# A change to a kernel

A Trainium2 kernel in raw Bass. Each change is traced through the code before it is run; then its result is given, and at the end why.

## The kernel

This version passes the check below. Parts that the changes do not touch are left out, as marked.

~~~python
from contextlib import ExitStack
import concourse.bass as bass
from concourse import mybir
F32 = mybir.dt.float32
F32R = mybir.dt.float32r
I32 = mybir.dt.int32
AX = mybir.AxisListType
ALU = mybir.AluOpType
ACT = mybir.ActivationFunctionType
P = 128
D = 128
NB, SEQ = 4, 1024
TOK = NB * SEQ
TILE = 512
SUB = TILE // P
NT = TOK // TILE
# ... lines 17 to 22 left out
HEADS, HD = 16, 8
# ... lines 24 to 51 left out
SQUARES = ["Wu", "Wgate", "Wstate", "Wdt", "WC", "Wout", "rW", "kW", "vW", "gW", "oW"]
LORAS = "rkvgd"
SQ = {n: i for i, n in enumerate(SQUARES)}
LA = {"r": (0, 0), "k": (0, 1), "v": (1, 0), "g": (1, 1), "d": (2, 0)}
class Steps:
    def __init__(self, eng, sem, before, held=None):
        self.eng, self.sem, self.before, self.held, self.n = eng, sem, before, held, 0
    def step(self, ins):
        ins.then_inc(self.sem, 1)
        self.n += 1
    def settle(self):
        self.eng.wait_ge(self.sem, self.before + self.n)
    def settle_apart(self):
        self.settle()
        self.eng.sem_inc(self.held, 1)
class Layer:
# ... lines 68 to 70 left out
    def sb(self, name, shape, dt=F32):
        return self.ctx.enter_context(self.nc.sbuf_tensor(f"{self.name}_{name}", shape, dt))
    def bank(self, name):
        return self.ctx.enter_context(self.nc.psum_tensor(f"{self.name}_{name}", [P, TILE], F32))
# ... lines 75 to 78 left out
        self.nc.clear_and_free_semaphores(self.sems)
        self.nc.all_engine_barrier()
def row(ap):
    return ap.rearrange("(a n) -> a n", a=1)
def of_tile(x, t):
    return x[:, bass.ds(t * SUB, SUB), :]
def of_group(x, t, s):
    return x[:, bass.ds(t * SUB + s, 1), :].rearrange("p a d -> p (a d)")
def setup(nc, ins, x, res, ident, block_diag, slots_x, later):
# ... lines 88 to 93 stand in the diff
        raw_cols = raw_la[LORA:LORA + COLS, 2, :]
        banks = [L.bank(f"bank{k}") for k in range(8)]
        small_in = L.sem("small_in")
        vectors_in = L.sem("vectors_in")
        x_in = L.sem("x_in")
        bias_in = L.sem("bias_in")
        cleared = L.sem("cleared")
        ready = L.sem("ready")
        turned = L.sem("turned")
        emptied = L.sem("emptied")
        split = L.sem("split")
        misc = L.sem("misc")
        block = ctx.enter_context(nc.Block())
        squares = [(raw_sq[:, k, :], P, P) for k in range(len(SQUARES))]
        squares += [(raw_la[:, k, :] if k < 2 else raw_la[0:LORA + COLS, k, :], P if k < 2 else LORA + COLS, P) for k in range(3)]
        squares += [(raw_lb[:, k, :] if k < 2 else raw_lb[:, k, 0:LORA], P, P if k < 2 else LORA) for k in range(3)]
# ... lines 110 to 116 stand in the diff
            def small(dst, src):
                sp.dma_start(dst, src).then_inc(small_in, 16)
            sp.dma_start(x[:, :, :], ins["L0_attn_x"].rearrange("b (g p) d -> p (b g) d", p=P)).then_inc(x_in, 16)
            sp.wait_ge(cleared, 1)
            for r in (0, LO_ROW):
                sp.dma_start(raw_bias[r:r + 1, :], ins["L0_ffn_b2"].rearrange("(a e) f -> a (e f)", a=1)).then_inc(bias_in, 16)
            small(ident[:, :], ins["const_ident"])
            small(block_diag[:, :], ins["const_block"])
# ... lines 125 to 127 left out
            small(res["gate_bias"][:, :], row(ins["L0_ffn_gate_b"]).broadcast_to([P, E]))
            small(res["post_g"][:, :], row(ins["L0_ffn_ln_g"]).broadcast_to([P, D]))
            small(res["post_b"][:, :], row(ins["L0_ffn_ln_b"]).broadcast_to([P, D]))
            for c, n in ((COL_LNW, "L1_attn_ln_w"), (COL_LNB, "L1_attn_ln_b")):
                small(raw_cols[c:c + 1, :].rearrange("a (h j) -> a h j", j=HD),
                      ins[n].rearrange("(a b j) -> a b j", a=1, b=1).broadcast_to([1, HEADS, HD]))
            sp.wait_ge(ready, 1)
            sp.dma_start(slots_x.rearrange("(t p) d -> p t d", p=P), res["zeros"][:, :, :].broadcast_to([P, PLACES // P, D]))\
# ... lines 136 to 141 left out
        def _(pool):
# ... lines 143 to 152 left out
            pool.memset(res["sel"][:, :, :], 0.0).then_inc(misc, 1)
            pool.wait_ge(small_in, 16 * total_small)
# ... lines 155 to 157 left out
            for j in range(HD):
                pool.tensor_copy(res["sel"][:, j, :].rearrange("p (h j) -> p h j", j=HD)[:, :, j],
                                 block_diag[:, :].rearrange("p (h j) -> p h j", j=HD)[:, :, j]).then_inc(misc, 1)
            pool.tensor_scalar_mul(res["head_mean"][:, :], block_diag[:, :], 1.0 / HD).then_inc(misc, 1)
            pool.wait_ge(misc, 4 + HD)
            pool.tensor_tensor(res["head_centre"][:, :], ident[:, :], res["head_mean"][:, :], ALU.subtract).then_inc(misc, 1)
        @block.scalar
        def _(act):
            def extra(dst, src):
                act.dma_start(dst, src).then_inc(small_in, 16)
# ... lines 168 to 179 left out
            for k, (dst, (src, rows, cols)) in enumerate(zip(outs, squares)):
                act.wait_ge(turned, k + 1)
                act.copy(dst, banks[k % 8][0:cols, 0:rows]).then_inc(emptied, 1)
        @block.tensor
        def _(pe):
            pe.wait_ge(small_in, 16 * total_small)
            pe.wait_ge(vectors_in, 16 * (len(VECTORS) + 1))
            for k, (src, rows, cols) in enumerate(squares):
                if k >= 8:
                    pe.wait_ge(emptied, k - 7)
                pe.transpose(banks[k % 8][0:cols, 0:rows], src, ident[0:rows, 0:rows]).then_inc(turned, 1)
        @block.vector
        def _(dve):
            dve.memset(raw_bias[:, :], 0.0).then_inc(cleared, 1)
            dve.wait_ge(ready, 1)
            dve.tensor_copy(res["bias_ones"][:, :], res["ones"][0:LO_ROW + 1, :])
            dve.wait_ge(bias_in, 32)
            lo = slice(LO_ROW, LO_ROW + 1)
            dve.tensor_copy(res["bias"][:, :], raw_bias[:, :]).then_inc(split, 1)
            dve.wait_ge(split, 1)
# ... lines 200 to 210 stand in the diff
        banks = [L.bank(f"bank{k}") for k in range(8)]
        turned = L.sem("turned")
        emptied = [L.sem("emptied_even"), L.sem("emptied_odd")]
        jobs = []
        for half, raw in enumerate(("raw_s1", "raw_s3")):
            for k in range(0, E * FI // P, 4):
                e = slice(k * P // FI, (k + 4) * P // FI)
                jobs.append(([res[raw][:, k + j, :] for j in range(4)], res["s13"][:, e, half * FI:(half + 1) * FI]))
# ... lines 219 to 225 left out
        def _(pe):
            pe.wait_ge(swiglu_in, 48)
            for k, (srcs, _dst) in enumerate(jobs):
                if k >= 8:
                    pe.wait_ge(emptied[k % 2], (k - 8) // 2 + 1)
                for j, src in enumerate(srcs):
                    last = pe.transpose(banks[k % 8][:, j * P:(j + 1) * P], src, ident[:, :])
                last.then_inc(turned, 1)
        @block.scalar
        def _(act):
            for k in range(0, len(jobs), 2):
                dst = jobs[k][1]
                act.wait_ge(turned, k + 1)
                act.copy(dst, bank_as(k, dst)).then_inc(emptied[0], 1)
        @block.vector
        def _(dve):
            for k in range(1, len(jobs), 2):
                dst = jobs[k][1]
                dve.wait_ge(turned, k + 1)
                dve.tensor_copy(dst, bank_as(k, dst)).then_inc(emptied[1], 1)
def rates(nc, res):
    with ExitStack() as ctx:
        L = Layer(nc, ctx, "rates")
        t1 = L.sb("t1", [P, 1])
        t2 = L.sb("t2", [P, 1])
        t3 = L.sb("t3", [P, 1])
# ... lines 252 to 265 left out
        def _(dve):
            dve.wait_ge(acted, 3)
            dve.scalar_tensor_tensor(t1[:, :], a_log, 0.0, t3[:, :], ALU.max, ALU.add).then_inc(summed, 1)
            dve.wait_ge(summed, 1)
            dve.tensor_scalar(res["neg_rate"][:, :], t1[:, :], RATE_EPS, -1.0, ALU.add, ALU.mult).then_inc(summed, 1)
def mixture(nc, name, kind, x, res, ident, slots_x, slots_y, slots_zeroed=None, weights_in=None):
# ... lines 272 to 291 left out
    with ExitStack() as ctx:
        L = Layer(nc, ctx, name)
        xn = L.sb("xn", [P, GROUPS, D])
        st, mv = L.sb("st", [P, GROUPS, 6]), L.sb("mv", [P, GROUPS, 2])
        ve, rstd = L.sb("ve", [P, GROUPS]), L.sb("rstd", [P, GROUPS])
        each = lambda n, *shape: [L.sb(f"{n}{p}", [P] + [PART_GROUPS[p] if d is G else d for d in shape]) for p in range(PARTS)]
# ... lines 298 to 302 left out
        steps = [L.sb(f"steps{p}", [P, E, PART_GROUPS[p] + 1]) for p in range(PARTS)]
        ends = [L.sb(f"ends{p}", [P, E, PART_GROUPS[p] + 1]) for p in range(PARTS)]
# ... lines 305 to 308 left out
        index = [L.sb(f"index{p}", [P, TOP, PART_GROUPS[p]], I32) for p in range(PARTS)]
        xT = L.sb("xT", [P, XT, TILE])
        ended = L.sb("ended", [1, MOST_TILES, E])
        expert = L.sb("expert", [1, LAG + NTILES + BODY])
        packed = L.sb("packed", [1, 2, ITERS])
        words = L.sb("words", [1, ITERS], I32)
        xs = L.sb("xs", [P, 2 * BODY, D])
        xsT = [L.sb(f"xsT{k}", [P, SET, P]) for k in range(2)]
        weights = L.sb("weights", [P, BODY, WIDE if gelu else FF])
        hid = L.sb("hid", [P, RING, F])
        sil = None if gelu else L.sb("sil", [P, BANKS, F])
        ys = [L.sb(f"ys{k}", [P, SET, D]) for k in range(2)]
        st2, mv2, ve2, rstd2 = each("st2", G, 6), each("mv2", G, 2), each("ve2", G), each("rstd2", G)
        small, large = (L.sb(n, [P, TOP * g, D]) for n, g in (("back_small", PART_GROUPS[0]), ("back_large", PART_GROUPS[1])))
# ... lines 323 to 331 left out
        chain, held = L.sem("dve_chain"), L.sem("held")
# ... lines 333 to 346 left out
        out_ready, y_done = L.sem("out_ready"), L.sem("y_done")
# ... lines 348 to 376 left out
        def _(sp):
# ... lines 378 to 387 left out
            def body(i, needs=None, loads=True):
                experts = experts_of(i + 1)
                for j in range(BODY):
                    sp.wait_ge(used, i * BODY + (j + 1 + BANKS))
                    sp.sem_inc(held, 1)
# ... lines 393 to 396 left out
                if loads:
                    sp.wait_ge(turned, i * 2 + 2)
                    sp.wait_ge(loaded, i * 16 + 32)
                    sp.sem_inc(held, 1)
# ... lines 401 to 422 left out
        def _(pe):
            def turn_tokens(p, q):
# ... lines 425 to 430 left out
                for s in range(SUB):
                    last = pe.transpose(early[p][q][:, s * P:(s + 1) * P], xn[:, n * SUB + s, :], ident[:, :])
# ... lines 433 to 446 left out
            def turn_set(k, half, i, odd):
                pe.wait_ge(loaded, i * 16 + 16)
                pe.wait_ge(set_ready, k + 1)
                for j in range(SET):
                    last = pe.transpose(turn[:, j * P:(j + 1) * P], xs[:, odd * BODY + half * SET + j, :], ident[:, :])
# ... lines 452 to 461 left out
            def second_products(s, j, e):
                pe.wait_ge(hid_ready, s + (1 + BANKS))
                pe.wait_ge(y_done, s + 1)
# ... lines 465 to 521 left out
        def _(act):
            def copy_set(k, half):
                act.wait_ge(turned, k + 1)
                act.wait_ge(h_ready, k * SET + SET)
                act.copy(xsT[half][:, :, :], turn[:, 0:SET * P].rearrange("p (j d) -> p j d", j=SET)).then_inc(set_ready, 1)
# ... lines 527 to 536 left out
            def store(k, odd):
                act.wait_ge(y_done, k * SET + SET + 2)
# ... lines 539 to 546 left out
            def copy_tokens(p, q):
# ... lines 548 to 550 left out
                act.copy(xT[:, n % XT, :], early[p][q][:, :]).then_inc(xt_copied, 1)
# ... lines 552 to 593 left out
        def _(dve):
            ch = Steps(dve, chain, 0, held)
            def stats(p):
# ... lines 597 to 604 left out
                dve.tensor_scalar(group(ve, p), mv[:, GROUP0[p]:GROUP0[p + 1], 1], EPS, None, ALU.add).then_inc(var_ready, 1)
            def normalise(p):
                dve.wait_ge(rstd_ready, p + 1)
                for n in range(QUAD0[p], QUAD0[p + 1]):
                    for g in range(n * SUB, (n + 1) * SUB):
                        last = dve.tensor_scalar(xn[:, g, :], x[:, g, :], mv[:, g, 0:1], rstd[:, g:g + 1], ALU.subtract, ALU.mult)
                    last.then_inc(xn_ready, 1)
            def route(p):
                dve.wait_ge(xt_used, QUAD0[p + 1] + XT)
                lg_ps = counts[p][:, 0:CW[p]].rearrange("p (g e) -> p g e", e=E)
                if gelu:
                    ch.step(dve.tensor_tensor(lg[p][:, :, :], lg_ps, res["gate_bias"][:, :].rearrange("p (a e) -> p a e", a=1)
                                              .broadcast_to([P, PART_GROUPS[p], E]), ALU.add))
# ... lines 618 to 624 left out
                dve.tensor_tensor(diff[p][:, :], top[p][:, :, 1], top[p][:, :, 0], ALU.subtract).then_inc(diff_ready, 1)
# ... lines 626 to 632 left out
                ch.step(dve.tensor_tensor(first[p][:, :, :], lg[p][:, :, :], top[p][:, :, 0:1].broadcast_to([P, PART_GROUPS[p], E]), ALU.is_equal))
            def gates(p):
                dve.wait_ge(e2_ready, p + 1)
                ch.settle()
                ch.step(dve.tensor_tensor(weight[p][:, :, :], first[p][:, :, :],
                                          e2[p][:, :].rearrange("p (s a) -> p s a", a=1).broadcast_to([P, PART_GROUPS[p], E]), ALU.max))
                ch.step(dve.tensor_scalar(diff[p][:, :], e2[p][:, :], 1.0, None, ALU.add))
                ch.settle()
                ch.step(dve.tensor_tensor(first[p][:, :, :], weight[p][:, :, :], mask[p][:, :, :], ALU.mult))
                ch.step(dve.reciprocal(den[p][:, :], diff[p][:, :]))
                ch.settle()
                ch.step(dve.tensor_tensor(gate[p][:, :, :], first[p][:, :, :],
                                          den[p][:, :].rearrange("p (s a) -> p s a", a=1).broadcast_to([P, PART_GROUPS[p], E]), ALU.mult))
                ch.settle()
                for k in range(TOP):
                    ch.step(dve.tensor_tensor(picked[p][:, k, :, :], pos[p][:, :, :],
                                              place[p][:, k, :].rearrange("p (g a) -> p g a", a=1).broadcast_to([P, PART_GROUPS[p], E]), ALU.is_equal))
                ch.settle()
                for k in range(TOP):
                    ch.step(dve.tensor_tensor(picked[p][:, k, :, :], picked[p][:, k, :, :], gate[p][:, :, :], ALU.mult))
                ch.settle()
                dve.tensor_reduce(own[p][:, :, :], picked[p][:, :, :, :], AX.X, ALU.add).then_inc(gates_ready, 1)
            def places(p):
# ... lines 656 to 662 left out
                ch.step(dve.tensor_reduce(n, steps[p][:, :, 0:PART_GROUPS[p]], AX.X, ALU.add))
                ch.settle()
                ch.step(dve.tensor_scalar(t1, n, 1.0 / P, 0.5 - 0.5 / P, ALU.mult, ALU.add))
                ch.settle()
                ch.step(dve.tensor_scalar(t2, t1, ROUND, None, ALU.add))
                ch.settle()
                ch.step(dve.tensor_scalar(tiles, t2, -ROUND, None, ALU.add))
                ch.settle()
                ch.step(dve.scalar_tensor_tensor(steps[p][:, :, PART_GROUPS[p]], tiles, float(P), n, ALU.mult, ALU.subtract))
                ch.settle()
                ch.step(dve.tensor_tensor_scan(ends[p][:, :, :].rearrange("p e g -> p (e g)"),
                                               res["ones"][:, 0:1].broadcast_to([P, E * (PART_GROUPS[p] + 1)]),
                                               steps[p][:, :, :].rearrange("p e g -> p (e g)"), 0.0, ALU.mult, ALU.add))
                ch.settle()
                ch.step(dve.tensor_tensor(by_expert(pos[p][:, :, :]), ends[p][:, :, 0:PART_GROUPS[p]], steps[p][:, :, 0:PART_GROUPS[p]], ALU.subtract))
                ch.settle()
                ch.step(dve.scalar_tensor_tensor(taken[p][:, :, :], rank, float(TILE0[p] * P + 1), pos[p][:, :, :], ALU.add, ALU.add))
                ch.step(dve.tensor_scalar(free[p][:, :, :], mask[p][:, :, :], -float(2 ** 20), float(2 ** 20), ALU.mult, ALU.add))
                ch.settle()
                ch.step(dve.tensor_tensor(pos[p][:, :, :], taken[p][:, :, :], mask[p][:, :, :], ALU.mult))
                ch.settle()
                ch.step(dve.tensor_reduce(place[p][:, 1, :], pos[p][:, :, :], AX.X, ALU.max))
                ch.step(dve.tensor_tensor(free[p][:, :, :], free[p][:, :, :], pos[p][:, :, :], ALU.add))
                ch.settle()
                ch.step(dve.tensor_reduce(place[p][:, 0, :], free[p][:, :, :], AX.X, ALU.min))
                ch.settle()
                dve.tensor_scalar(index[p][:, :, :], place[p][:, :, :], -1.0, None, ALU.add).then_inc(index_ready, 1)
            def table(p):
                tiles = PART_TILES[p]
                ch.step(dve.tensor_tensor(ended[:, 0:tiles, :], res["tile_start"][:, 0:tiles].rearrange("p (t a) -> p t a", a=1)
                                          .broadcast_to([1, tiles, E]), ends[p][0:1, :, PART_GROUPS[p]:].rearrange("p e a -> p a e")
                                          .broadcast_to([1, tiles, E]), ALU.is_ge))
                ch.settle()
                tile_expert = expert[:, LAG + TILE0[p]:LAG + TILE0[p + 1]]
                ch.step(dve.tensor_reduce(tile_expert, ended[:, 0:tiles, :], AX.X, ALU.add))
# ... lines 698 to 703 left out
                for d in reversed(range(DIGITS - 1)):
                    to = packed[:, d % 2, lo:hi] if d else words[:, lo:hi]
                    ins = dve.scalar_tensor_tensor(to, so_far, float(E), digit(d), ALU.mult, ALU.add)
# ... lines 707 to 712 left out
            def multiply(s, j):
                dve.wait_ge(sil_ready, s + 1)
                dve.wait_ge(out_ready, s + 1)
                dve.tensor_tensor(hid[:, j % RING, :], sil[:, j, :], hb[j][:, FI:2 * FI], ALU.mult).then_inc(hid_ready, 1)
            def output(s, j, kk):
# ... lines 718 to 720 left out
                dve.tensor_copy(ys[j // SET][:, j % SET, :], ob[j % 2][:, 0:D]).then_inc(y_done, 1)
# ... lines 722 to 730 left out
            def combine(p, q):
# ... lines 732 to 735 left out
                for g in gs:
                    last = dve.scalar_tensor_tensor(y[0][:, g, :], y[1][:, g, :], own[p][:, 1, g:g + 1], y[0][:, g, :], ALU.mult, ALU.add)
# ... lines 738 to 740 left out
                if not gelu:
                    xt = x[:, GROUP0[p] + q * SUB:GROUP0[p] + (q + 1) * SUB, :]
                    dve.scalar_tensor_tensor(xt, y[0][:, wide, :], 0.5, xt, ALU.mult, ALU.add).then_inc(combined, 1)
            def norm(p, q):
# ... lines 745 to 757 left out
                dve.tensor_scalar(ve2[p][:, wide], mv2[p][:, wide, 1], EPS, None, ALU.add).then_inc(var2, 1)
            def finish(p, q):
# ... lines 760 to 764 left out
                for g in gs:
                    last = dve.tensor_scalar(y[1][:, g, :], y[0][:, g, :], mv2[p][:, g, 0:1], rstd2[p][:, g:g + 1], ALU.subtract, ALU.mult)
# ... lines 767 to 769 left out
                ch.step(dve.tensor_tensor(y[0][:, wide, :], y[1][:, wide, :], res["post_g"][:, :].rearrange("p (a d) -> p a d", a=1)
                                          .broadcast_to([P, SUB, D]), ALU.mult))
# ... lines 772 to 775 left out
                dve.tensor_tensor(xt, xt, y[0][:, wide, :], ALU.add).then_inc(combined, 1)
            dve.sem_inc(y_done, 2)
# ... lines 778 to 843 left out
        def _(pool):
# ... lines 845 to 856 left out
            def shift(p):
                xt = x[:, GROUP0[p]:GROUP0[p + 1], :]
                pool.tensor_tensor(xt, xt, res["post_b"][:, :].rearrange("p (a d) -> p a d", a=1).broadcast_to([P, PART_GROUPS[p], D]), ALU.add)\
# ... lines 860 to 914 left out
def state_space(nc, x, res, ident):
    STEPS_OF_TIME = SEQ // TILE
    col = lambda n: res["cols"][:, COL[n]:COL[n] + 1]
    w = lambda n: res["sqT"][:, SQ[n], :]
    with ExitStack() as ctx:
        L = Layer(nc, ctx, "ssm")
        per_batch = lambda n, shape=(P, TILE): [L.sb(f"{n}{b}", list(shape)) for b in range(NB)]
# ... lines 922 to 924 left out
        carry = per_batch("carry", (P, 1))
        st, mv, ve, rstd = per_batch("st", (P, SUB, 6)), per_batch("mv", (P, SUB, 2)), per_batch("ve", (P, SUB)), per_batch("rstd", (P, SUB))
        bank_a = [L.bank(f"bank_a{b}") for b in range(NB)]
        bank_b = [L.bank(f"bank_b{b}") for b in range(NB)]
        names = ("var_ready", "rstd_ready", "xn_ready", "xt_ps", "xt_ready", "ug_ready", "u_ready", "tanh_done", "sg_done",
                 "dt_ready", "bt_ready", "abs_done", "exp_done", "ln_done", "max_done", "dt_done", "decay_done",
                 "scan_done", "y_ready", "gated", "z_ready", "out_ready", "chain", "held")
        (var_ready, rstd_ready, xn_ready, xt_ps, xt_ready, ug_ready, u_ready, tanh_done, sg_done, dt_ready, bt_ready,
         abs_done, exp_done, ln_done, max_done, dt_done, decay_done, scan_done, y_ready, gated, z_ready, out_ready,
         chain, held) = (L.sem(n) for n in names)
        block = ctx.enter_context(nc.Block())
        @block.tensor
        def _(pe):
            with pe.Fori(0, STEPS_OF_TIME) as k:
                c = k * NB
                for b in range(NB):
                    pe.wait_ge(xn_ready, c + b + 1)
                    for s in range(SUB):
                        last = pe.transpose(bank_a[b][:, s * P:(s + 1) * P], xn[b][:, s, :], ident[:, :])
                    last.then_inc(xt_ps, 1)
                for b in range(NB):
                    pe.wait_ge(xt_ready, c + b + 1)
                    pe.matmul(bank_a[b][:, :], w("Wu"), xT[b][:, :], start=True, stop=True)
                    pe.matmul(bank_b[b][:, :], w("Wgate"), xT[b][:, :], start=True, stop=True).then_inc(ug_ready, 1)
                for b in range(NB):
                    pe.wait_ge(u_ready, c + b + 1)
                    pe.matmul(bank_a[b][:, :], w("Wdt"), u[b][:, :], start=True, stop=True).then_inc(dt_ready, 1)
                    pe.wait_ge(sg_done, c + b + 1)
                    pe.matmul(bank_b[b][:, :], w("Wstate"), u[b][:, :], start=True, stop=True).then_inc(bt_ready, 1)
                for b in range(NB):
                    pe.wait_ge(scan_done, c + b + 1)
                    pe.matmul(bank_a[b][:, :], w("WC"), h[b][:, :], start=True, stop=True).then_inc(y_ready, 1)
# ... lines 957 to 962 left out
        def _(act):
            with act.Fori(0, STEPS_OF_TIME) as k:
                c = k * NB
                for b in range(NB):
                    act.wait_ge(xt_ps, c + b + 1)
                    act.copy(xT[b][:, :], bank_a[b][:, :]).then_inc(xt_ready, 1)
                for b in range(NB):
                    act.wait_ge(ug_ready, c + b + 1)
                    act.copy(u[b][:, :], bank_a[b][:, :]).then_inc(u_ready, 1)
                    act.activation(sg[b][:, :], bank_b[b][:, :], ACT.Tanh, scale=0.5).then_inc(tanh_done, 1)
                for b in range(NB):
                    act.wait_ge(dt_ready, c + b + 1)
                    act.activation(ab[b][:, :], bank_a[b][:, :], ACT.Abs, bias=col("L0_attn_b_dt")).then_inc(abs_done, 1)
# ... lines 976 to 985 left out
        def _(dve):
            for b in range(NB):
                last = dve.memset(carry[b][:, :], 0.0)
            last.then_inc(chain, 1)
            CHAIN = 5 * NB
            with dve.Fori(0, STEPS_OF_TIME) as k:
                c = k * NB
                ch = Steps(dve, chain, k * CHAIN + 1, held)
# ... lines 994 to 1003 left out
                for b in range(NB):
                    dve.tensor_scalar(ve[b][:, :], mv[b][:, :, 1], EPS, None, ALU.add).then_inc(var_ready, 1)
                for b in range(NB):
                    dve.wait_ge(rstd_ready, c + b + 1)
                    for s in range(SUB):
                        last = dve.tensor_scalar(xn[b][:, s, :], of_group(x, k + b * STEPS_OF_TIME, s), mv[b][:, s, 0:1],
                                                 rstd[b][:, s:s + 1], ALU.subtract, ALU.mult)
                    last.then_inc(xn_ready, 1)
                for b in range(NB):
                    dve.wait_ge(tanh_done, c + b + 1)
                    dve.scalar_tensor_tensor(sg[b][:, :], sg[b][:, :], 1.0, bank_b[b][:, :], ALU.add, ALU.mult).then_inc(sg_done, 1)
                for b in range(NB):
                    dve.wait_ge(dt_ready, c + b + 1)
                    dve.wait_ge(abs_done, c + b + 1)
                    dve.tensor_scalar(dt[b][:, :], bank_a[b][:, :], col("L0_attn_b_dt"), 0.0, ALU.add, ALU.max).then_inc(max_done, 1)
                for b in range(NB):
                    dve.wait_ge(ln_done, c + b + 1)
                    dve.wait_ge(max_done, c + b + 1)
                    dve.tensor_tensor(dt[b][:, :], dt[b][:, :], ab[b][:, :], ALU.add).then_inc(dt_done, 1)
# ... lines 1023 to 1025 left out
                for b in range(NB):
                    dve.wait_ge(bt_ready, c + b + 1)
                    ch.settle()
                    ch.step(dve.scalar_tensor_tensor(nbt[b][:, :], dt[b][:, :], 1.0, bank_b[b][:, :], ALU.subtract, ALU.mult))
                for b in range(NB):
                    ch.settle()
                    dve.tensor_tensor_scan(h[b][:, :], dt[b][:, :], nbt[b][:, :], carry[b][:, 0:1], ALU.mult, ALU.subtract)\
                        .then_inc(scan_done, 1)
                for b in range(NB):
                    dve.wait_ge(scan_done, c + b + 1)
                    ch.step(dve.tensor_copy(carry[b][:, :], h[b][:, TILE - 1:TILE]))
                for b in range(NB):
                    dve.wait_ge(y_ready, c + b + 1)
                    dve.scalar_tensor_tensor(sg[b][:, :], bank_a[b][:, :], 0.5, sg[b][:, :], ALU.mult, ALU.mult).then_inc(gated, 1)
                for b in range(NB):
                    dve.wait_ge(gated, c + b + 1)
                    dve.scalar_tensor_tensor(sg[b][:, :], xT[b][:, :], col("L0_attn_D"), sg[b][:, :], ALU.mult, ALU.add)\
                        .then_inc(z_ready, 1)
                for b in range(NB):
                    dve.wait_ge(out_ready, c + b + 1)
                    xt = of_tile(x, k + b * STEPS_OF_TIME)
                    dve.tensor_tensor(xt, xt, bank_b[b][:, :].rearrange("p (s d) -> p s d", s=SUB), ALU.add)
                assert ch.n == CHAIN
# ... lines 1049 to 1054 left out
def receptance(nc, x, res, ident, block_diag):
    STEPS_OF_TIME = SEQ // TILE
    col = lambda n: res["cols"][:, COL[n]:COL[n] + 1]
    w = lambda n: res["sqT"][:, SQ[n], :]
    with ExitStack() as ctx:
        L = Layer(nc, ctx, "rwkv")
        per_batch = lambda n, shape=(P, TILE): [L.sb(f"{n}{b}", list(shape)) for b in range(NB)]
        xn = per_batch("xn", (P, SUB, D))
        xT = per_batch("xT", (P, TILE + 1))
        spare = lambda n: [res[n][:, :, :].rearrange("p a b -> p (a b)")[:, b * TILE:(b + 1) * TILE] for b in range(NB)]
        dx, lx = spare("raw_s1"), spare("raw_s3")
# ... lines 1066 to 1071 stand in the diff
        bank_b = [L.bank(f"bank_b{b}") for b in range(NB)]
        S = {}
# ... lines 1074 to 1080 stand in the diff
        NP = len(LORAS)
        mid = lambda b: xT[b][:, 1:TILE + 1]
        y = [xn[b][:, :, :].rearrange("p s d -> p (s d)") for b in range(NB)]
        T = lambda b, k: tw[b][:, k, 0:TILE]
        @block.tensor
        def _(pe):
            with pe.Fori(0, STEPS_OF_TIME) as k:
                c = k * NB
                for b in range(NB):
                    pe.wait_ge(S["xn_ready"], c + b + 1)
                    for s in range(SUB):
                        last = pe.transpose(bank_a[b][:, s * P:(s + 1) * P], xn[b][:, s, :], ident[:, :])
                    last.then_inc(S["xt_ps"], 1)
                for b in range(NB):
                    pe.wait_ge(S["lx_ready"], c + b + 1)
                    pe.matmul(bank_a[b][:, :], res["laT"][:, 0, :], lx[b][:, :], start=True, stop=True).then_inc(S["la_rk"], 1)
                    pe.matmul(bank_b[b][:, :], res["laT"][:, 1, :], lx[b][:, :], start=True, stop=True).then_inc(S["la_vg"], 1)
                for b in range(NB):
                    pe.wait_ge(S["tanh_rk"], c + b + 1)
                    pe.matmul(bank_a[b][0:LORA, :], res["laT"][:, 2, 0:LORA], lx[b][:, :], start=True, stop=True).then_inc(S["la_d"], 1)
                def expand(n, p):
                    pair, half = LA[p]
                    rows = slice(half * LORA, (half + 1) * LORA)
                    for b in range(NB):
# ... lines 1105 to 1108 left out
                        pe.matmul(bank_a[b][:, :], res["lbT"][rows, pair, :], tw[b][rows, pair, 0:TILE], start=True, stop=True)\
                            .then_inc(S["lb_ready"], 1)
                def project(n, p):
                    for b in range(NB):
# ... lines 1113 to 1115 left out
                        else:
                            pe.wait_ge(S["copied"], k * (3 * NB) + (n - 1) * NB + b + 1)
# ... lines 1118 to 1122 left out
                for b in range(NB):
                    pe.wait_ge(S["xin_ready"], k * (NP * NB) + 4 * NB + b + 1)
                    pe.matmul(bank_a[b][0:LORA, :], res["laT"][:, 2, 0:LORA], q["d"][b][:, :], start=True, stop=True).then_inc(S["la_d2"], 1)
                for b in range(NB):
                    pe.wait_ge(S["tanh_d2"], c + b + 1)
                    pe.wait_ge(S["sg_done"], c + b + 1)
                    pe.matmul(bank_b[b][:, :], res["lbT"][0:LORA, 2, :], tw[b][0:LORA, 2, 0:TILE], start=True, stop=True).then_inc(S["lb_d2"], 1)
                for b in range(NB):
                    pe.wait_ge(S["ruk_done"], c + b + 1)
                    pe.matmul(bank_a[b][:, :], block_diag[:, :], lx[b][:, :], start=True, stop=True).then_inc(S["bonus_ps"], 1)
                def values(j):
# ... lines 1134 to 1142 stand in the diff
                        pe.matmul(bank_b[b][:, :], res["sel"][:, j, :], T(b, 2), start=j == 0, stop=j == HD - 1).then_inc(S["sum_done"], 1)
                for j in range(HD):
                    values(j)
                    if j >= 1:
                        head_sums(j - 1)
                head_sums(HD - 1)
                for b in range(NB):
                    pe.wait_ge(S["y_done"], c + b + 1)
                    pe.matmul(bank_a[b][:, :], res["head_centre"][:, :], y[b], start=True, stop=True).then_inc(S["centred"], 1)
                for b in range(NB):
                    pe.wait_ge(S["squared"], c + b + 1)
                    pe.matmul(bank_b[b][:, :], res["head_mean"][:, :], lx[b][:, :], start=True, stop=True).then_inc(S["var_ps"], 1)
# ... lines 1155 to 1160 left out
        def _(act):
            for b in range(NB):
                last = act.activation(xT[b][:, TILE:TILE + 1], ident[:, 0:1], ACT.Copy, scale=0.0)
            last.then_inc(S["acts"], 1)
            act.wait_ge(S["acts"], 1)
            with act.Fori(0, STEPS_OF_TIME) as k:
                c = k * NB
                for b in range(NB):
                    act.wait_ge(S["xt_ps"], c + b + 1)
                    act.copy(xT[b][:, 0:1], xT[b][:, TILE:TILE + 1]).then_inc(S["acts"], 1)
                for b in range(NB):
                    act.wait_ge(S["acts"], c + b + 2)
                    act.copy(mid(b), bank_a[b][:, :]).then_inc(S["xt_ready"], 1)
                for b in range(NB):
                    act.wait_ge(S["la_rk"], c + b + 1)
                    act.activation(T(b, 0), bank_a[b][:, :], ACT.Tanh).then_inc(S["tanh_rk"], 1)
                    act.wait_ge(S["la_vg"], c + b + 1)
                    act.activation(T(b, 1), bank_b[b][:, :], ACT.Tanh).then_inc(S["tanh_vg"], 1)
                for b in range(NB):
                    act.wait_ge(S["la_d"], c + b + 1)
                    act.activation(tw[b][0:LORA, 2, 0:TILE], bank_a[b][0:LORA, :], ACT.Tanh).then_inc(S["tanh_d"], 1)
                for n, p in enumerate("rkv"):
                    for b in range(NB):
# ... lines 1184 to 1189 stand in the diff
                    act.wait_ge(S["la_d2"], c + b + 1)
                    act.activation(tw[b][0:LORA, 2, 0:TILE], bank_a[b][0:LORA, :], ACT.Tanh).then_inc(S["tanh_d2"], 1)
                for b in range(NB):
                    act.wait_ge(S["lb_d2"], c + b + 1)
                    act.activation(q["d"][b][:, :], bank_b[b][:, :], ACT.Exp, bias=col("L1_attn_d_ll")).then_inc(S["exp1"], 1)
# ... lines 1195 to 1200 stand in the diff
                for b in range(NB):
                    act.wait_ge(S["var_ps"], c + b + 1)
                    act.activation(lx[b][:, :], bank_b[b][:, :], ACT.Ln, bias=res["eps"][:, 0:1]).then_inc(S["ln_done"], 1)
                for b in range(NB):
                    act.wait_ge(S["ln_done"], c + b + 1)
                    act.activation(lx[b][:, :], lx[b][:, :], ACT.Exp, scale=-0.5).then_inc(S["rs_done"], 1)
        @block.vector
# ... lines 1208 to 1218 stand in the diff
                    ch.step(last)
                ch.settle_apart()
                for b in range(NB):
                    for s in range(SUB):
                        last = dve.bn_aggr(mv[b][:, s, :], st[b][:, s, :])
                    ch.step(last)
                ch.settle()
                for b in range(NB):
                    dve.tensor_scalar(ve[b][:, :], mv[b][:, :, 1], EPS, None, ALU.add).then_inc(S["var_ready"], 1)
                for b in range(NB):
                    dve.wait_ge(S["rstd_ready"], c + b + 1)
                    for s in range(SUB):
                        last = dve.tensor_scalar(xn[b][:, s, :], of_group(x, k + b * STEPS_OF_TIME, s), mv[b][:, s, 0:1],
                                                 rstd[b][:, s:s + 1], ALU.subtract, ALU.mult)
                    last.then_inc(S["xn_ready"], 1)
                for b in range(NB):
                    dve.wait_ge(S["xt_ready"], c + b + 1)
                    dve.tensor_tensor(dx[b][:, :], xT[b][:, 0:TILE], mid(b), ALU.subtract).then_inc(S["dx_ready"], 1)
                for b in range(NB):
                    dve.wait_ge(S["dx_ready"], c + b + 1)
                    dve.scalar_tensor_tensor(lx[b][:, :], dx[b][:, :], col("L1_attn_xw"), mid(b), ALU.mult, ALU.add).then_inc(S["lx_ready"], 1)
                def mix(n, p):
                    for b in range(NB):
                        dve.wait_ge(S["lb_ready"], k * (NP * NB) + n * NB + b + 1)
                        dve.scalar_tensor_tensor(q[p][b][:, :], bank_a[b][:, :], col(f"L1_attn_{p}_ll"), dx[b][:, :], ALU.add, ALU.mult)\
                            .then_inc(S["scaled"], 1)
                for n, p in enumerate(LORAS):
                    mix(n, p)
                    if n == 4:
                        for b in range(NB):
                            dve.wait_ge(S["copied"], k * (3 * NB) + 2 * NB + b + 1)
# ... lines 1250 to 1255 stand in the diff
                    dve.wait_ge(S["bonus_ps"], c + b + 1)
                    dve.tensor_tensor(v[b][:, :], v[b][:, :], bank_a[b][:, :], ALU.mult).then_inc(S["bonus_done"], 1)
# ... lines 1258 to 1277 stand in the diff
                for b in range(NB):
                    dve.wait_ge(S["rs_done"], c + b + 1)
                    dve.tensor_tensor(y[b], bank_a[b][:, :], lx[b][:, :], ALU.mult).then_inc(S["normed"], 1)
                for b in range(NB):
                    dve.wait_ge(S["normed"], c + b + 1)
                    dve.tensor_scalar(y[b], y[b], res["cols"][:, COL_LNW:COL_LNW + 1], res["cols"][:, COL_LNB:COL_LNB + 1],
                                      ALU.mult, ALU.add).then_inc(S["shifted"], 1)
                for b in range(NB):
                    dve.wait_ge(S["shifted"], c + b + 1)
                    dve.scalar_tensor_tensor(y[b], q["g"][b][:, :], 0.5, y[b], ALU.mult, ALU.mult).then_inc(S["o_ready"], 1)
                for b in range(NB):
                    dve.wait_ge(S["out_ready"], c + b + 1)
                    xt = of_tile(x, k + b * STEPS_OF_TIME)
                    dve.tensor_tensor(xt, xt, bank_b[b][:, :].rearrange("p (s d) -> p s d", s=SUB), ALU.add)
                assert ch.n == CHAIN
        @block.gpsimd
        def _(pool):
            with pool.Fori(0, STEPS_OF_TIME) as k:
                for b in range(NB):
                    pool.wait_ge(S["var_ready"], k * NB + b + 1)
                    pool.tensor_tensor(rstd[b][:, :], ve[b][:, :], res["neg_half"][:, 0:SUB], ALU.pow).then_inc(S["rstd_ready"], 1)
                for n, p in enumerate(LORAS):
                    for b in range(NB):
                        pool.wait_ge(S["scaled"], k * (NP * NB) + n * NB + b + 1)
                        pool.tensor_tensor(q[p][b][:, :], q[p][b][:, :], mid(b), ALU.add).then_inc(S["xin_ready"], 1)
# ... lines 1303 to 1308 stand in the diff
                        pool.tensor_tensor(T(b, 2), tw[b][:, j % 2, 0:TILE], q["r"][b][:, :], ALU.mult).then_inc(S["m_done"], 1)
def store(nc, x, out):
    with ExitStack() as ctx:
        stored = Layer(nc, ctx, "store").sem("stored")
        block = ctx.enter_context(nc.Block())
        @block.sync
        def _(sp):
            sp.dma_start(out.rearrange("b (g p) d -> p (b g) d", p=P), x[:, :, :]).then_inc(stored, 16)
            sp.wait_ge(stored, 16)
def build(nc, ins, out, layers=6):
    with ExitStack() as ctx:
        def sb(name, shape, dt=F32):
            return ctx.enter_context(nc.sbuf_tensor(name, shape, dt))
        x = sb("x", [P, NT * SUB, D])
        ident = sb("ident", [P, P])
# ... lines 1324 to 1335 stand in the diff
        slots_y = nc.dram_tensor("slots_y", (PLACES, D), F32).ap()
        with ExitStack() as raw:
            for n, shape in (("raw_s1", [P, E * FI // P, D]), ("raw_s3", [P, E * FI // P, D]), ("raw_s2", [P, E, FI])):
                res[n] = raw.enter_context(nc.sbuf_tensor(n, shape, F32))
            with ExitStack() as first:
                for n, shape, dt in (("w1", [P, E, WIDE], F32), ("w2", [P, E * FF // P, D], F32),
                                     ("bias", [LO_ROW + 1, E * D], F32R), ("bias_ones", [LO_ROW + 1, P], F32R)):
                    res[n] = first.enter_context(nc.sbuf_tensor(n, shape, dt))
                setup(nc, ins, x, res, ident, block_diag, slots_x, later)
                rates(nc, res)
                if layers > 0:
                    mixture(nc, "gelu0", "gelu", x, res, ident, slots_x, slots_y, later["slots_zeroed"], later["gelu_in"])
                if layers > 1:
                    state_space(nc, x, res, ident)
                if layers > 2:
                    mixture(nc, "gelu1", "gelu", x, res, ident, slots_x, slots_y)
            for n, shape in (("s13", [P, E, FF]), ("s2", [P, E * FI // P, D])):
                res[n] = raw.enter_context(nc.sbuf_tensor(n, shape, F32))
            if layers > 3:
                swiglu_weights(nc, res, ident, later["swiglu_in"])
                mixture(nc, "swiglu0", "swiglu", x, res, ident, slots_x, slots_y)
            if layers > 4:
                receptance(nc, x, res, ident, block_diag)
            if layers > 5:
                mixture(nc, "swiglu1", "swiglu", x, res, ident, slots_x, slots_y)
# ... lines 1361 to 1368 left out
def kernel(**inputs):
# ... lines 1370 to 1377 left out
    given["const_block"] = _np.kron(_np.eye(HEADS, dtype=_np.float32), _np.ones((HD, HD), _np.float32))
# ... lines 1379 to 1388 left out
~~~

## The check

Each version is built for the chip and then run in the instruction-level simulator with its race detector on. The run must end, and the outputs must be finite and agree with the reference within bounds. A version can fail by a data race, a semaphore race, a deadlock, NaN or inf, wrong values, a read of memory that it has not written, or a refusal by the build. The simulator fills memory that was never written with NaN and refuses most reads of bytes that still belong to an earlier tile.

## Change 1, to the kernel above

~~~diff
--- before.py
+++ after.py
@@ -88,6 +88,7 @@
     with ExitStack() as ctx:
         L = Layer(nc, ctx, "setup")
         raw_bias = L.sb("raw_bias", [LO_ROW + 1, E * D])
+        row_of_j = L.sb("row_of_j", [P, HD])
         raw_sq = L.sb("raw_sq", [P, len(SQUARES), P])
         raw_la = L.sb("raw_la", [P, 3, P])
         raw_lb = L.sb("raw_lb", [P, 3, P])
@@ -110,7 +111,6 @@
         outs = [res["sqT"][:, k, :] for k in range(len(SQUARES))]
         outs += [res["laT"][:, k, :] if k < 2 else res["laT"][:, k, 0:LORA + COLS] for k in range(3)]
         outs += [res["lbT"][:, k, :] if k < 2 else res["lbT"][0:LORA, k, :] for k in range(3)]
-        n_small = len(squares)
         total_small = 8 + 2 + (len(SQUARES) - 1 + 2 * len(LORAS) + 1)
         @block.sync
         def _(sp):
@@ -200,11 +200,11 @@
             dve.tensor_tensor(raw_bias[lo, :], raw_bias[lo, :], res["bias"][lo, :].bitcast(F32), ALU.subtract).then_inc(split, 1)
             dve.wait_ge(split, 2)
             dve.tensor_copy(res["bias"][lo, :], raw_bias[lo, :])
-            dve.wait_ge(emptied, n_small)
+            dve.wait_ge(small_in, 16 * total_small)
+            dve.tensor_reduce(row_of_j[:, :], ident[:, :].rearrange("p (h j) -> p j h", j=HD), AX.X, ALU.add).then_inc(split, 1)
+            dve.wait_ge(split, 3)
             for j in range(HD):
-                dve.tensor_copy(res["v_each"][:, j, :].rearrange("p (h i) -> p h i", i=HD),
-                                res["sqT"][:, SQ["vW"], :].rearrange("p (h j) -> p h j", j=HD)[:, :, j:j + 1]
-                                .broadcast_to([P, HEADS, HD]))
+                dve.tensor_scalar(res["spread"][:, j, :], block_diag[:, :], row_of_j[:, j:j + 1], None, ALU.mult)
 def swiglu_weights(nc, res, ident, swiglu_in):
     with ExitStack() as ctx:
         L = Layer(nc, ctx, "swiglu_weights")
@@ -1066,6 +1066,7 @@
         tw = per_batch("tw", (P, 3, TILE + 1))
         q = {p: per_batch("q" + p) for p in LORAS}
         v = spare("raw_s2")
+        vh, vl = ([L.sb(f"{n}{b}", [P, TILE], F32R) for b in range(NB)] for n in ("vh", "vl"))
         carry = per_batch("carry", (P, HD))
         st, mv, ve, rstd = per_batch("st", (P, SUB, 6)), per_batch("mv", (P, SUB, 2)), per_batch("ve", (P, SUB)), per_batch("rstd", (P, SUB))
         bank_a = [L.bank(f"bank_a{b}") for b in range(NB)]
@@ -1074,7 +1075,7 @@
         for n in ("var_ready", "rstd_ready", "xn_ready", "xt_ps", "xt_ready", "dx_ready", "lx_ready", "la_rk", "la_vg", "la_d",
                   "tanh_rk", "tanh_vg", "tanh_d", "lb_ready", "scaled", "xin_ready", "proj_ready", "copied", "tanh_g", "sg_done",
                   "la_d2", "tanh_d2", "lb_d2", "exp1", "w_ready", "ruk_done", "bonus_ps", "bonus_done",
-                  "ve_ready", "kv_done", "scan_done", "carried", "m_done", "sum_done", "y_done", "centred", "squared", "var_ps",
+                  "vh_ready", "vl_ready", "ve_ready", "kv_done", "first_ready", "scan_done", "carried", "m_done", "sum_done", "y_done", "centred", "squared", "var_ps",
                   "ln_done", "rs_done", "normed", "shifted", "o_ready", "out_ready", "chain", "held", "acts"):
             S[n] = L.sem(n)
         block = ctx.enter_context(nc.Block())
@@ -1134,9 +1135,11 @@
                     for b in range(NB):
                         if j == 0:
                             pe.wait_ge(S["bonus_done"], c + b + 1)
+                            pe.wait_ge(S["vl_ready"], c + b + 1)
                         else:
                             pe.wait_ge(S["kv_done"], k * (HD * NB) + (j - 1) * NB + b + 1)
-                        pe.matmul(bank_a[b][:, :], res["v_each"][:, j, :], q["v"][b][:, :], start=True, stop=True).then_inc(S["ve_ready"], 1)
+                        pe.matmul(bank_a[b][:, :], res["spread"][:, j, :], vh[b][:, :], start=True, stop=False)
+                        pe.matmul(bank_a[b][:, :], res["spread"][:, j, :], vl[b][:, :], start=False, stop=True).then_inc(S["ve_ready"], 1)
                 def head_sums(j):
                     for b in range(NB):
                         pe.wait_ge(S["m_done"], k * (HD * NB) + j * NB + b + 1)
@@ -1184,6 +1187,9 @@
                         act.wait_ge(S["proj_ready"], k * (4 * NB) + n * NB + b + 1)
                         act.copy({"r": q["r"], "k": q["k"], "v": v}[p][b][:, :], bank_b[b][:, :]).then_inc(S["copied"], 1)
                 for b in range(NB):
+                    act.wait_ge(S["copied"], k * (3 * NB) + 2 * NB + b + 1)
+                    act.copy(vh[b][:, :], v[b][:, :]).then_inc(S["vh_ready"], 1)
+                for b in range(NB):
                     act.wait_ge(S["proj_ready"], k * (4 * NB) + 3 * NB + b + 1)
                     act.activation(q["g"][b][:, :], bank_b[b][:, :], ACT.Tanh, scale=0.5).then_inc(S["tanh_g"], 1)
                 for b in range(NB):
@@ -1195,6 +1201,18 @@
                 for b in range(NB):
                     act.wait_ge(S["exp1"], c + b + 1)
                     act.activation(q["d"][b][:, :], q["d"][b][:, :], ACT.Exp, scale=-1.0).then_inc(S["w_ready"], 1)
+                for j in range(HD):
+                    n = k * (HD * NB) + j * NB
+                    for b in range(NB):
+                        if j == 0 and b == 0:
+                            act.wait_ge(S["carried"], k * (HD * NB) + 1)
+                        if j >= 2:
+                            act.wait_ge(S["m_done"], k * (HD * NB) + (j - 2) * NB + b + 1)
+                        act.copy(tw[b][:, j % 2, 0:1], carry[b][:, j:j + 1]).then_inc(S["first_ready"], 1)
+                    for b in range(NB):
+                        act.wait_ge(S["first_ready"], n + b + 1)
+                        act.wait_ge(S["scan_done"], n + b + 1)
+                        act.copy(carry[b][:, j:j + 1], tw[b][:, j % 2, TILE:TILE + 1]).then_inc(S["carried"], 1)
                 for b in range(NB):
                     act.wait_ge(S["centred"], c + b + 1)
                     act.activation(lx[b][:, :], bank_a[b][:, :], ACT.Square).then_inc(S["squared"], 1)
@@ -1208,11 +1226,11 @@
         def _(dve):
             for b in range(NB):
                 last = dve.tensor_copy(carry[b][:, :], res["state0"][:, :])
-            last.then_inc(S["chain"], 1)
-            CHAIN = (2 + HD) * NB
+            last.then_inc(S["carried"], 1)
+            CHAIN = 2 * NB
             with dve.Fori(0, STEPS_OF_TIME) as k:
                 c = k * NB
-                ch = Steps(dve, S["chain"], k * CHAIN + 1, S["held"])
+                ch = Steps(dve, S["chain"], k * CHAIN, S["held"])
                 for b in range(NB):
                     for s in range(SUB):
                         last = dve.bn_stats(st[b][:, s, :], of_group(x, k + b * STEPS_OF_TIME, s))
@@ -1250,6 +1268,9 @@
                             dve.scalar_tensor_tensor(lx[b][:, :], q["r"][b][:, :], col("L1_attn_u"), q["k"][b][:, :], ALU.mult, ALU.mult)\
                                 .then_inc(S["ruk_done"], 1)
                 for b in range(NB):
+                    dve.wait_ge(S["vh_ready"], c + b + 1)
+                    dve.tensor_tensor(vl[b][:, :], v[b][:, :], vh[b][:, :].bitcast(F32), ALU.subtract).then_inc(S["vl_ready"], 1)
+                for b in range(NB):
                     dve.wait_ge(S["tanh_g"], c + b + 1)
                     dve.scalar_tensor_tensor(q["g"][b][:, :], q["g"][b][:, :], 1.0, bank_b[b][:, :], ALU.add, ALU.mult).then_inc(S["sg_done"], 1)
                 for b in range(NB):
@@ -1258,20 +1279,20 @@
                 for j in range(HD):
                     n = k * (HD * NB) + j * NB
                     for b in range(NB):
+                        if j >= 1:
+                            dve.wait_ge(S["scan_done"], n - NB + (b + 1))
                         dve.wait_ge(S["ve_ready"], n + b + 1)
                         dve.tensor_tensor(dx[b][:, :], q["k"][b][:, :], bank_a[b][:, :], ALU.mult).then_inc(S["kv_done"], 1)
-                        if j >= 2:
-                            dve.wait_ge(S["m_done"], k * (HD * NB) + (j - 2) * NB + b + 1)
-                        ch.step(dve.tensor_copy(tw[b][:, j % 2, 0:1], carry[b][:, j:j + 1]))
                     for b in range(NB):
                         if j == 0:
                             dve.wait_ge(S["w_ready"], c + b + 1)
+                            dve.wait_ge(S["carried"], k * (HD * NB) + 1)
+                        if j >= 2:
+                            dve.wait_ge(S["m_done"], k * (HD * NB) + (j - 2) * NB + b + 1)
+                            dve.wait_ge(S["carried"], k * (HD * NB) + (j - 2) * NB + b + 2)
                         dve.wait_ge(S["kv_done"], n + b + 1)
                         dve.tensor_tensor_scan(tw[b][:, j % 2, 1:TILE + 1], q["d"][b][:, :], dx[b][:, :], carry[b][:, j:j + 1],
                                                ALU.mult, ALU.add).then_inc(S["scan_done"], 1)
-                    for b in range(NB):
-                        dve.wait_ge(S["scan_done"], n + b + 1)
-                        dve.tensor_copy(carry[b][:, j:j + 1], tw[b][:, j % 2, TILE:TILE + 1]).then_inc(S["carried"], 1)
                 for b in range(NB):
                     dve.wait_ge(S["sum_done"], k * (HD * NB) + (HD - 1) * NB + b + 1)
                     dve.tensor_tensor(y[b], bank_b[b][:, :], v[b][:, :], ALU.add).then_inc(S["y_done"], 1)
@@ -1303,6 +1324,7 @@
                 for j in range(HD):
                     n = k * (HD * NB) + j * NB
                     for b in range(NB):
+                        pool.wait_ge(S["first_ready"], n + b + 1)
                         pool.wait_ge(S["scan_done"], n + b + 1)
                         if j >= 1:
                             pool.wait_ge(S["sum_done"], k * (HD * NB) + (j - 1) * NB + b + 1)
@@ -1324,12 +1346,13 @@
         block_diag = sb("block_diag", [P, P])
         res = {}
         for n, shape in (("sqT", [P, len(SQUARES), P]), ("laT", [P, 3, P]), ("lbT", [P, 3, P]),
-                         ("v_each", [P, HD, P]), ("sel", [P, HD, P]), ("head_mean", [P, P]), ("head_centre", [P, P]),
+                         ("sel", [P, HD, P]), ("head_mean", [P, P]), ("head_centre", [P, P]),
                          ("state0", [P, HD]), ("neg_rate", [P, 1]), ("floor", [P, 1]), ("eps", [P, 1]), ("neg_half", [P, MOST]),
                          ("e_temp", [P, MOST]), ("e_one", [P, MOST]), ("replace", [P, GROUPS, 8]), ("gate_bias", [P, E]),
                          ("gate0", [P, E]), ("before", [P, P]), ("ones", [P, P]), ("tile_start", [1, MOST_TILES]), ("zeros", [P, 1, D]),
                          ("post_g", [P, D]), ("post_b", [P, D])):
             res[n] = sb(n, shape)
+        res["spread"] = sb("spread", [P, HD, P], F32R)
         res["cols"] = res["laT"][:, 2, LORA:LORA + COLS]
         later = {n: nc.alloc_semaphore(name=n) for n in ("slots_zeroed", "swiglu_in", "gelu_in")}
         slots_x = nc.dram_tensor("slots_x", (PLACES, D), F32).ap()
~~~

### Trace

1. Hunks in order.
- setup: adds `row_of_j` [P, 8]; drops `n_small`; the DVE tail waits on `small_in` rather than `emptied`, bumps `split` to 3, and fills `res["spread"]` in place of `v_each`.
- receptance: adds `vh`, `vl` (F32R, [P, 512], four each) and semaphores `vh_ready`, `vl_ready`, `first_ready`.
- PE `values(j)`: one F32 matmul becomes two F32R matmuls into `bank_a[b]`.
- ACT: copies v into `vh`; a new j loop writes column 0 of `tw` and saves the carry.
- DVE: `carried` gets the initial increment; `CHAIN = 2 * NB`; computes `vl`; column-0 and carry copies are removed, and waits are moved or added.
- Pool: extra `first_ready` wait.
- build: `v_each` out, `spread` in as F32R.

2. Setup tail. `small_in` at 16 * total_small covers `ident` and `block_diag`, since both go through `small(...)`; PE and Pool already use that full-count wait. Increments of `split`: 1 after the first bias copy, 2 after the subtract, 3 after the reduce. `wait_ge(split, 3)` comes before `row_of_j` is read as a pointer scalar, which is the same-engine hazard the Trainium skill's VectorE page warns about. It is covered.

3. Meaning of `spread`. row_of_j[p, j] = sum over h of ident[p, 8h + j], which is 1 when p mod 8 = j. So spread[p, j, m] is 1 only for p = 8*(m//8) + j. The matmul gives out[m] = v[8*(m//8) + j]. The old weight took column 8h + j of vW for every i in head h, applied to q["v"]: the same row of v. For j=3, m=17: row 19 both ways. Values match.

4. Dropped wait on `emptied`. With 17 squares, PE waits only up to 16-7 = 9, so increments 10 to 17 now have no waiter before the clear. Could the clear overtake them? In the passing `swiglu_weights` the final increments of `emptied` also have no waiter, and the last `bias` copy had none at block exit. Lines 75 to 78 and the block's exit are not printed, but the new situation is of a kind the exit has to handle already. `sqT` has no remaining reader in setup, since its only one was the removed copy.

5. Operand types. `spread`, `vh` and `vl` are all F32R, written by instructions whose output is F32R (DVE `tensor_scalar`, ACT copy, DVE `tensor_tensor`). Both operands of each matmul are F32R. The subtract reads `vh` through `.bitcast(F32)`, as the bias split does. With weights of 0 or 1, vh + vl restores nearly all of v. An ACT write into F32R is not printed elsewhere, and the Trainium skill does not say how it rounds; a small doubt remains.

6. PSUM. The first matmul is start=True, stop=False, the second start=False, both over the whole of `bank_a[b]`. By the PSUM page of the Trainium skill the first clears the bits and sets them, so the second adds. Nothing else on PE writes that bank between the two; `head_sums` uses `bank_b`. For j>=1 the pair starts after `kv_done` of j-1; for j=0 after `bonus_done`.

7. v, vh, vl. `copied` per k: r 1..4, k 5..8, v 9..12. ACT waits 12k + 8 + b + 1, right for v[b]. DVE waits `vh_ready` before reading v and `vh`, and its in-place bonus multiply of v comes later in its stream, hence after ACT's read. PE waits `vl_ready`, which implies `vh`. At k=1 ACT rewrites `vh` after `proj_ready` of k=1, behind the PE matmuls of k=0, which complete in order; DVE rewrites `vl` after having waited every `ve_ready` of k=0. Ordered.

8. `carried` arithmetic. Initial value 1 from DVE, then 32 per k from ACT. ACT's increment for (j, b) makes it 32k + 4j + b + 2. At k=0 the waits for 1 can only be met first by DVE's increment, as ACT increments nothing before its own wait for 1. At k=1 the wait for 33 needs all 32. For j=2, b=0, k=0 DVE waits 2, made by (0,0); for j=7, b=3, k=1 it waits 32+20+3+2 = 57, made by (5,3): 32+20+3+2 = 57. Exact.

9. Column 0 of `tw`. At j=0 and 1 ACT has no `m_done` wait. Can PE still be reading T(b,0) or T(b,1)? ACT waited `lb_d2` for every b, and that matmul follows all the LoRA expansions on PE, which complete in order. For j>=2, `m_done` of j-2 frees the slot from Pool. Pool now waits `first_ready` n+b+1 as well as `scan_done`, so it reads 0:512 complete. The scan writes 1:513, disjoint from column 0.

10. Carry. ACT reads carry[:, j] into column 0, then waits `first_ready` and `scan_done` before overwriting it, so both readers have finished. Reads at k=1 follow `carried` >= 33. The scan at j>=2 overwrites column 512 only after `carried` of j-2, so ACT's read of slot j%2 is complete. Slots 0 and 1 at k=1 are protected by the wait for 33.

11. dx. DVE rewrites `dx[b]` at j>=1 after `scan_done` n-4+b+1, the scan of j-1 for b. The removed self wait for j=7 is replaced by `sum_done` of j=7, which passes through Pool's `scan_done` wait. Sound.

12. Chain count. Remaining steps are 4 bn_stats and 4 bn_aggr, 8 = 2*NB, so the assertion holds. Base k*8 fits, since the initial increment moved to `carried`; at k=1 the first wait is 12.

13. Deadlock. DVE kv(0), scans(0); ACT has written the first columns after `w_ready`; Pool m(0); PE values(1), head_sums(0), values(2). DVE scan(2) needs m(0) and carry(0), both of which need only scan(0) and column 0. ACT j=2 needs m(0). Pool m(1) needs sum(0). In the last trip PE head_sums(7) needs m(7), which needs sum(6) and scan(7). Earlier, ACT's vh copy needs only `copied` and precedes `tanh_g`, while DVE's vl precedes sg; no cycle.

14. Space. `vh` and `vl` add 16 KiB. hb[j][:, FI:2*FI] lies in one 512-wide bank, so FI <= 256; with E=8, receptance comes to roughly 183 KiB. E is not printed, so the total stays an estimate below the 208 KiB limit.

15. Weighing: no fault has been followed to a failure. The riskiest new access is ACT's carry traffic against DVE's scans, closed by `dve.wait_ge(S["carried"], k * (HD * NB) + (j - 2) * NB + b + 2)` and ACT's `scan_done` wait. Residual risks are space and F32R rounding on ACT. The forecast is that the version passes.

Verdict before the run: it passes the check (chance of passing: 85 in 100).

### Result

The version passed the check.

## Why change 1 passed

A near version failed with a data race:

~~~text
RaceCondition: Single-core race (core 0)
WRITE(raw_s1) without proper synchronization with prior op READ(raw_s1) which is DVE instruction #2002, but this WRITE is only synchronized with DVE instructions through #2001.
[cut]
~~~

From that version to this one:

~~~diff
--- before.py
+++ after.py
@@ -1205,8 +1205,11 @@
                     n = k * (HD * NB) + j * NB
                     for b in range(NB):
+                        if j == 0 and b == 0:
+                            act.wait_ge(S["carried"], k * (HD * NB) + 1)
                         if j >= 2:
                             act.wait_ge(S["m_done"], k * (HD * NB) + (j - 2) * NB + b + 1)
                         act.copy(tw[b][:, j % 2, 0:1], carry[b][:, j:j + 1]).then_inc(S["first_ready"], 1)
                     for b in range(NB):
+                        act.wait_ge(S["first_ready"], n + b + 1)
                         act.wait_ge(S["scan_done"], n + b + 1)
                         act.copy(carry[b][:, j:j + 1], tw[b][:, j % 2, TILE:TILE + 1]).then_inc(S["carried"], 1)
@@ -1224,9 +1227,9 @@
             for b in range(NB):
                 last = dve.tensor_copy(carry[b][:, :], res["state0"][:, :])
-            last.then_inc(S["chain"], 1)
+            last.then_inc(S["carried"], 1)
             CHAIN = 2 * NB
             with dve.Fori(0, STEPS_OF_TIME) as k:
                 c = k * NB
-                ch = Steps(dve, S["chain"], k * CHAIN + 1, S["held"])
+                ch = Steps(dve, S["chain"], k * CHAIN, S["held"])
                 for b in range(NB):
                     for s in range(SUB):
@@ -1277,4 +1280,6 @@
                     n = k * (HD * NB) + j * NB
                     for b in range(NB):
+                        if j >= 1:
+                            dve.wait_ge(S["scan_done"], n - NB + (b + 1))
                         dve.wait_ge(S["ve_ready"], n + b + 1)
                         dve.tensor_tensor(dx[b][:, :], q["k"][b][:, :], bank_a[b][:, :], ALU.mult).then_inc(S["kv_done"], 1)
@@ -1282,6 +1287,8 @@
                         if j == 0:
                             dve.wait_ge(S["w_ready"], c + b + 1)
+                            dve.wait_ge(S["carried"], k * (HD * NB) + 1)
                         if j >= 2:
                             dve.wait_ge(S["m_done"], k * (HD * NB) + (j - 2) * NB + b + 1)
+                            dve.wait_ge(S["carried"], k * (HD * NB) + (j - 2) * NB + b + 2)
                         dve.wait_ge(S["kv_done"], n + b + 1)
                         dve.tensor_tensor_scan(tw[b][:, j % 2, 1:TILE + 1], q["d"][b][:, :], dx[b][:, :], carry[b][:, j:j + 1],
~~~

The weakest place is DVE reusing `dx[b]`, which `spare("raw_s1")` places in `raw_s1`. Each scan reads `dx[b]`, and the next j overwrites it. The old `scan_done` wait before the carry copy went to ACT with that copy. The remaining waits do not replace it: `ve_ready` of j needs `kv_done` of j-1, which precedes the scans of j-1, and from j=2 on, by PE's order, `m_done` of j-2, which reaches only the scans of j-2.

In this version `if j >= 1: dve.wait_ge(S["scan_done"], n - NB + (b + 1))` closes it. For k=0, j=1, b=0 it waits for 1, the first scan.

The near version lacked that line. Its message reports a WRITE of `raw_s1` against a READ by DVE #2002, synchronized only through #2001. The pair is not named. Likely #2002 is the b=0 scan and #2001 the b=3 product just before it, since the later `kv_done` wait for b=3 covers the product but no scan. The rule, from the message, is that the checker wants a DVE overwrite like this one ordered by a wait or an explicit drain even after an earlier DVE read. The other added waits guard `carry` and `tw`; no run shows them missing one at a time (not run).

The trace in hindsight. Step 11 decided it: "after `scan_done` n-4+b+1, the scan of j-1 for b". The counts hold on recount: `carried` 33 at k=1, 57 for j=7, b=3, and the chain wait of 12.

Step 7 leaves a gap: it orders ACT's read of v before the bonus multiply, but not DVE's own read for `vl`. That is closed by `bonus_ps`, since PE first waits `sg_done`, issued after `vl`.

Step 4 rested on left-out exit lines, and step 14 on a guessed E. The pass settles, for the checker, the unwaited `emptied` increments, the space and the ACT write into F32R; it settles nothing for the chip.

To carry over. When a copy moves from one engine to another, list what its removed wait also ordered on the old engine, such as the next overwrite of a buffer that an earlier instruction there still reads, and find a wait that covers it for each j and b.
